# A change to a kernel

A Trainium2 kernel in Tile for eight cores. Each change is traced through the code before it is run; then its result is given, and at the end why.

## The inputs

From the reference program:

~~~python
kernel_name = 'mk_flamingo_gated_d2_seqx_r8_b66513'
~~~

The reference program's inputs, by name, type and shape, before any split over the cores:

~~~text
x: bfloat16 [4, 256, 512]
ctx_4096: bfloat16 [4, 64, 512]
g_xattn: bfloat16 [2]
g_ffn: bfloat16 [2]
L0_xattn_Wq: bfloat16 [512, 4096]
L0_xattn_bq: bfloat16 [4096]
L0_xattn_Wkv: bfloat16 [512, 2048]
L0_xattn_bkv: bfloat16 [2048]
L0_xattn_Wo: bfloat16 [4096, 512]
L0_xattn_bo: bfloat16 [512]
L0_ffn_w_gate_up: bfloat16 [2752, 512]
L0_ffn_w_down: bfloat16 [512, 1376]
L1_xattn_Wq: bfloat16 [512, 4096]
L1_xattn_Wk: bfloat16 [512, 1024]
L1_xattn_Wv: bfloat16 [512, 1024]
L1_xattn_Wo: bfloat16 [4096, 512]
L1_xattn_q_norm_w: bfloat16 [128]
L1_xattn_k_norm_w: bfloat16 [128]
L1_ffn_base_W: bfloat16 [512, 512]
L1_ffn_gate_W: bfloat16 [28, 512]
L1_ffn_lora_A: bfloat16 [28, 8, 512]
L1_ffn_lora_B: bfloat16 [28, 512, 8]
~~~

## The kernel

This version passes the check below.

~~~python
import math
from contextlib import ExitStack
from concourse import bass, mybir
from concourse.libnrt import (
    PhysicalAddress,
    get_dma_mask_from_physical,
    logical_to_physical_core_id,
)
from concourse.masks import make_identity
F32 = mybir.dt.float32
BF = mybir.dt.bfloat16
AF = mybir.ActivationFunctionType
OP = mybir.AluOpType
AX = mybir.AxisListType
PAIRS = ("core_a", "core_b")
ISQ = 128.0 ** -0.5
def input_shard_spec():
    return {
        "x": (PAIRS, None, None),
        "ctx_4096": (PAIRS, None, None),
        "L0_xattn_Wq": (None, "hbm"),
        "L0_xattn_bq": ("hbm",),
        "L0_xattn_Wo": ("hbm", None),
        "L1_xattn_Wq": (None, "hbm"),
        "L1_xattn_Wk": (None, "hbm"),
        "L1_xattn_Wv": (None, "hbm"),
        "L1_xattn_Wo": ("hbm", None),
    }
def _target(arm, rank):
    chip = arm.logical - arm.logical % 8
    dst = logical_to_physical_core_id(
        (chip + rank) % 128, arm.node_id_4, trn_type="TRN2"
    )
    mask = get_dma_mask_from_physical(arm.pa.phys, dst)
    return PhysicalAddress.from_phys(dst), mask
def kernel(tc, ins, outs):
    nc = tc.nc
    out = outs[0][:]
    ins = {k: v[:] for k, v in ins.items()}
    pid = nc.partition_id()
    par = pid % 2
    POOL = mybir.EngineType.Pool
    ET = mybir.EngineType
    with ExitStack() as es:
        cp = es.enter_context(tc.tile_pool(name="const", bufs=1))
        wp = es.enter_context(tc.tile_pool(name="wts", bufs=1))
        ap = es.enter_context(tc.tile_pool(name="acts", bufs=1))
        tp = es.enter_context(tc.tile_pool(name="tmp", bufs=3))
        pt = es.enter_context(
            tc.tile_pool(name="pt", bufs=1, space=bass.MemoryType.PSUM)
        )
        pa = es.enter_context(
            tc.tile_pool(name="pa", bufs=1, space=bass.MemoryType.PSUM)
        )
        ps_scope = ExitStack()
        ps = ps_scope.enter_context(
            tc.tile_pool(name="ps", bufs=4, space=bass.MemoryType.PSUM)
        )
        es.enter_context(tc.manual_schedule(engines={ET.PE, ET.Activation, ET.DVE, ET.Pool, ET.SP}))
        dve, act, pool, pe = nc.vector, nc.scalar, nc.gpsimd, nc.tensor
        def psum():
            return ps.tile([128, 512], F32, tag="s", name="ps_s")
        turn = {"t": 0, "a": 0}
        def bank(pool_, kind, which, shape, dt):
            if which is None:
                which = turn[kind]
                turn[kind] ^= 1
            return pool_.tile(shape, dt, tag=f"{kind}{which}", name=f"ps_{kind}{which}")
        def pst(n=1024, which=None, dt=BF):
            return bank(pt, "t", which, [128, n], dt)
        def acc(which=None):
            return bank(pa, "a", which, [128, 512], F32)
        def copy(eng, dst, src):
            return eng.copy(dst, src) if eng is act else eng.tensor_copy(dst, src)
        ld, ld2, ld3 = nc.sync.dma_start, nc.scalar.dma_start, nc.gpsimd.dma_start
        x_own = ap.tile([128, 512], BF, name="x_own")
        x_oth = ap.tile([128, 512], BF, name="x_oth")
        ctx = ap.tile([128, 512], BF, name="ctx")
        xin = ins["x"]
        ld2(out=x_oth[:], in_=xin[0, bass.ds(128 - par * 128, 128), :])
        act.preload_act_table_set("natural_log_exp_and_others")
        ld(out=x_own[:], in_=xin[0, bass.ds(par * 128, 128), :])
        ld(out=ctx[0:64, :], in_=ins["ctx_4096"][0])
        ld(out=ctx[64:128, :], in_=ins["ctx_4096"][0])
        def kin(w):
            return w.rearrange("(k p) n -> p k n", p=128)
        wk0 = wp.tile([128, 4, 512], BF, tag="wC", name="wk0")
        wv0 = wp.tile([128, 4, 512], BF, tag="wD", name="wv0")
        wkv = kin(ins["L0_xattn_Wkv"])
        ld(out=wk0[:], in_=wkv[:, :, bass.ds(par * 512, 512)])
        ld(out=wv0[:], in_=wkv[:, :, bass.ds(par * 512 + 1024, 512)])
        rows = cp.tile([32, 128], BF, name="rows")
        rows2 = cp.tile([32, 128], BF, name="rows2")
        dve.memset(rows[:], 0.0)
        dve.memset(rows2[:], 0.0)
        wq0 = wp.tile([128, 4, 2048], BF, tag="wA", name="wq0")
        wq0_d = kin(ins["L0_xattn_Wq"])
        for c in range(4):
            ld(out=wq0[:, :, c * 512:(c + 1) * 512], in_=wq0_d[:, :, c * 512:(c + 1) * 512])
        wo0 = wp.tile([128, 16, 512], BF, tag="wB", name="wo0")
        wo0_d = kin(ins["L0_xattn_Wo"])
        for c in range(4):
            ld(out=wo0[:, c * 4:c * 4 + 4, :], in_=wo0_d[:, c * 4:c * 4 + 4, :])
        wg = wp.tile([128, 6, 512], BF, tag="wA2", name="wg")
        wu = wp.tile([128, 6, 512], BF, tag="wU", name="wu")
        gu_d = ins["L0_ffn_w_gate_up"]
        for w, o in ((wg, 0), (wu, 1376)):
            ld(out=w[:, 0:5, :], in_=gu_d[bass.ds(par * 688 + o, 640), :].rearrange("(c p) h -> p c h", p=128))
            ld(out=w[0:48, 5, :], in_=gu_d[bass.ds(par * 688 + (o + 640), 48), :])
        wdn = wp.tile([128, 4, 688], BF, name="wdn")
        ld(out=wdn[:], in_=ins["L0_ffn_w_down"][:, bass.ds(par * 688, 688)].rearrange("(c p) i -> p c i", p=128))
        wgT = [wp.tile([128, 4, 688], BF, name=f"wgT{i}") for i in range(2)]
        wuT = [wp.tile([128, 4, 688], BF, name=f"wuT{i}") for i in range(2)]
        wdT = [wp.tile([128, 6, 512], BF, name=f"wdT{i}") for i in range(2)]
        ident = cp.tile([128, 128], BF, name="ident")
        make_identity(nc, ident[:])
        eps5 = cp.tile([128, 1], F32, name="eps5")
        dve.memset(eps5[:], 1e-5)
        eps6 = cp.tile([128, 1], F32, name="eps6")
        dve.memset(eps6[:], 1e-6)
        lisq = cp.tile([128, 1], F32, name="lisq")
        dve.memset(lisq[:], -0.5 * math.log(128.0))
        ones = cp.tile([128, 1], BF, name="ones")
        dve.memset(ones[:], 1.0)
        ld3(out=rows[16:20, :], in_=ins["L0_xattn_bkv"].rearrange("(h d) -> h d", d=128)[bass.ds(par * 4, 4), :])
        ld3(out=rows[20:24, :], in_=ins["L0_xattn_bkv"].rearrange("(h d) -> h d", d=128)[bass.ds(par * 4 + 8, 4), :])
        ld3(out=rows[0:16, :], in_=ins["L0_xattn_bq"].rearrange("(h d) -> h d", d=128))
        gates = cp.tile([128, 4], BF, name="gates")
        ld3(out=gates[:, 0:2], in_=ins["g_xattn"][None, :].broadcast_to([128, 2]))
        ld3(out=gates[:, 2:4], in_=ins["g_ffn"][None, :].broadcast_to([128, 2]))
        bo = cp.tile([128, 512], BF, name="bo")
        ld3(out=bo[:], in_=ins["L0_xattn_bo"][None, :].broadcast_to([128, 512]))
        ld3(out=rows2[0:1, :], in_=ins["L1_xattn_q_norm_w"][None, :])
        ld3(out=rows2[1:2, :], in_=ins["L1_xattn_k_norm_w"][None, :])
        recv_a = ap.tile([128, 512], BF, name="recv_a")
        recv_x = ap.tile([128, 4, 128], BF, name="recv_x")
        recv_b = ap.tile([128, 512], BF, name="recv_b")
        recv_f = [ap.tile([128, 8, 256], BF, name=f"recv_f{j}") for j in range(2)]
        for j in range(2):
            pool.memset(recv_f[j][:], 0.0)
        pool.memset(wdT[0][:, 5, :], 0.0)
        vz = ap.tile([128, 2, 512], BF, name="vz")
        pool.memset(vz[:], 0.0)
        wk1 = wp.tile([128, 4, 512], BF, tag="wC", name="wk1")
        wv1 = wp.tile([128, 4, 512], BF, tag="wD", name="wv1")
        wb = wp.tile([128, 4, 512], BF, name="wb")
        wq1 = wp.tile([128, 4, 2048], BF, tag="wB", name="wq1")
        wo1 = wp.tile([128, 16, 512], BF, tag="wA", name="wo1")
        la = wp.tile([112, 2, 512], BF, name="la")
        gw = wp.tile([28, 512], BF, name="gw")
        lbn = wp.tile([112, 128, 8], BF, tag="wU", name="lbn")
        lbp = wp.tile([112, 8, 128], BF, name="lbp")
        lb = wp.tile([112, 2, 512], BF, name="lb")
        def transpose4(dst, src, eng=dve):
            p = pst(512)
            for k in range(4):
                pe.transpose(p[:, k * 128:(k + 1) * 128], src[:, k * 128:(k + 1) * 128], ident[:])
            copy(eng, dst, p[:].rearrange("p (k t) -> p k t", k=4))
        def ln_stats(src, name):
            st = tp.tile([128, 6], F32, tag="bst", name="st_" + name)
            mv = tp.tile([128, 2], F32, tag="bmv", name="mv_" + name)
            rs = tp.tile([128, 1], F32, tag="brs", name="rs_" + name)
            dve.bn_stats(st[:], src)
            dve.bn_aggr(mv[:], st[:])
            act.activation(rs[:], mv[:, 1:2], AF.Ln, bias=eps5[:])
            act.activation(rs[:], rs[:], AF.Exp, scale=-0.5)
            return mv, rs
        def ln_apply(src, mv, rs, name):
            xl = tp.tile([128, 512], BF, tag="h", name="xl_" + name)
            dve.tensor_scalar(xl[:], src, mv[:, 0:1], rs[:], OP.subtract, OP.mult)
            return xl
        def layernorm(src, name):
            return ln_apply(src, *ln_stats(src, name), name)
        ctxT = ap.tile([128, 4, 128], BF, name="ctxT")
        xT = ap.tile([128, 4, 2, 128], BF, tag="xv", name="xT")
        s1 = ln_stats(x_oth[:], "x1")
        s0 = ln_stats(x_own[:], "x0")
        transpose4(ctxT[:], ctx)
        xl1 = ln_apply(x_oth[:], *s1, "x1")
        xl0 = ln_apply(x_own[:], *s0, "x0")
        transpose4(xT[:, :, 1, :], xl1)
        transpose4(xT[:, :, 0, :], xl0, act)
        bT_ps = pst(1024)
        pe.transpose(bT_ps[:, 0:32], rows[:], ident[0:32, 0:32])
        bT = cp.tile([128, 32], F32, name="bT")
        dve.tensor_copy(bT[:], bT_ps[:, 0:32])
        te = cp.tile([128, 4], F32, name="te")
        tg = cp.tile([128, 4], F32, name="tg")
        act.activation(te[:], gates[:], AF.Exp, scale=-2.0)
        dve.tensor_scalar(te[:], te[:], 1e30, 1.0, OP.min, OP.add)
        dve.reciprocal(te[:], te[:])
        dve.tensor_scalar(tg[:], te[:], 2.0, -1.0, OP.mult, OP.add)
        xb = ap.tile([128, 512], F32, name="xb")
        pool.tensor_scalar(xb[:], bo[:], tg[:, 0:1], None, OP.mult)
        pool.tensor_tensor(xb[:], xb[:], x_own[:], OP.add)
        kT0 = ap.tile([128, 4, 64], BF, name="kT0")
        vT0 = ap.tile([128, 4, 64], BF, name="vT0")
        for w, dst, bcol in ((wk0, kT0, 16), (wv0, vT0, 20)):
            p = acc()
            for h in range(4):
                for k in range(4):
                    pe.matmul(p[:, h * 64:(h + 1) * 64], w[:, k, h * 128:(h + 1) * 128],
                              ctxT[:, k, 0:64], start=k == 0, stop=k == 3)
            dve.tensor_tensor(
                dst[:], p[:, 0:256].rearrange("p (h t) -> p h t", h=4),
                bT[:, bcol:bcol + 4].unsqueeze(2).broadcast_to([128, 4, 64]), OP.add)
        qT0 = ap.tile([128, 16, 2, 128], BF, tag="q", name="qT0")
        vw = ap.tile([128, 8, 512], BF, tag="vo", name="vw")
        pT0 = ap.tile([128, 2, 8, 128], BF, tag="pk", name="pT0")
        def l0_q(t, eng):
            p = psum()
            for j in range(2):
                h = 2 * t + j
                for k in range(4):
                    pe.matmul(p[:, j * 256:(j + 1) * 256], wq0[:, k, h * 128:(h + 1) * 128],
                              xT[:, k, :, :], start=k == 0, stop=k == 3)
            for j in range(2):
                h = 2 * t + j
                src = p[:, j * 256:(j + 1) * 256].rearrange("p (b t) -> p b t", b=2)
                if eng is act:
                    act.activation(qT0[:, h, :, :], src, AF.Identity, bias=bT[:, h:h + 1])
                else:
                    dve.tensor_scalar(qT0[:, h, :, :], src, bT[:, h:h + 1], None, OP.add)
        def l0_vw(j, eng):
            p = psum()
            for i in range(2):
                pe.matmul(p[i * 64:(i + 1) * 64, :], vT0[:, j // 2, :], wo0[:, 2 * j + i, :], start=True, stop=True)
            copy(eng, vw[:, j, :], p[:])
        sc = {}
        def l0_s(blk, half):
            p = acc()
            for i in range(8):
                h = half * 8 + i
                pe.matmul(p[:, i * 64:(i + 1) * 64], qT0[:, h, blk, :], kT0[:, h // 4, :], start=True, stop=True)
            sc[blk, half] = p
        def l0_sa(blk, half):
            p3 = sc[blk, half][:].rearrange("p (h t) -> p h t", h=8)
            mx = tp.tile([128, 8], F32, tag="mx0", name="mx0")
            dve.tensor_reduce(mx[:], p3, AX.X, OP.max)
            sc[blk, half] = (p3, mx)
        def l0_se(blk, half):
            p3, mx = sc[blk, half]
            sb = tp.tile([128, 8, 64], F32, tag="f", name="sb0")
            dve.tensor_tensor(sb[:], p3, mx[:].unsqueeze(2).broadcast_to([128, 8, 64]), OP.subtract)
            e = tp.tile([128, 8, 64], BF, tag="e0", name="e0", bufs=2)
            act.activation(e[:], sb[:], AF.Exp, scale=ISQ)
            sc[blk, half] = e
        def l0_sb(blk, half):
            e = sc[blk, half]
            sm = tp.tile([128, 8], F32, tag="sm0", name="sm0")
            dve.tensor_reduce(sm[:], e[:], AX.X, OP.add)
            rc = tp.tile([128, 8], F32, tag="rc0", name="rc0")
            dve.reciprocal(rc[:], sm[:])
            pn = tp.tile([128, 8, 64], BF, tag="pn0", name="pn0", bufs=4)
            pool.tensor_tensor(pn[:], e[:], rc[:].unsqueeze(2).broadcast_to([128, 8, 64]), OP.mult)
            sc[blk, half] = pn
        def l0_sc(blk, half, eng):
            transpose4(pT0[:, blk, half * 4:half * 4 + 4, :], sc[blk, half][:].rearrange("p h t -> p (h t)"), eng)
        def l0_out(blk, last=True):
            p = acc()
            for j in range(8):
                pe.matmul(p[:], pT0[:, blk, j, :], vw[:, j, :], start=j == 0, stop=last and j == 7)
            return p
        for t, eng in enumerate((act, dve, act, dve)):
            l0_q(t, eng)
        l0_q(4, act)
        l0_s(1, 0)
        l0_s(0, 0)
        l0_sa(1, 0)
        l0_se(1, 0)
        l0_q(5, act)
        l0_sa(0, 0)
        l0_sb(1, 0)
        l0_q(6, act)
        l0_se(0, 0)
        l0_q(7, act)
        l0_sb(0, 0)
        with tc.collective(
            replica_groups=[list(range(8))],
            shared_outs=[recv_a[:], recv_x[:], recv_b[:], recv_f[0][:], recv_f[1][:], wgT[1][:], wuT[1][:], wdT[1][:]],
            sems=8,
        ) as cc:
            def send_partner(dst, src, slot):
                for arm in tc.SwitchCoreId([POOL]):
                    pa_, mask = _target(arm, (arm.logical % 8) ^ 1)
                    cc.remote_dma(dst, src, remote_sem=cc.sems[slot], pid=pa_.pnc, routing_id=pa_.rid, dma_engine_mask=mask)
            def recv(dst, slot):
                cc.wait_inc(cc.sems[slot], 16, acquire=[dst])
            def warm(n):
                p = psum()
                for _ in range(n):
                    pe.matmul(p[:], ident[:], vw[:, 0, :], start=True, stop=True)
            def t_tile():
                return ps.tile([128, 1024], BF, tag="s", name="ps_tt")
            def gu_transpose(src, dst, c, eng):
                p = t_tile()
                for i, n in ((0, 128), (1, 128 if c < 4 else 48)):
                    for k in range(4):
                        pe.transpose(p[:, (i * 4 + k) * 128:(i * 4 + k) * 128 + n], src[0:n, c + i, k * 128:(k + 1) * 128], ident[0:n, 0:n])
                if c < 4:
                    copy(eng, dst[:, :, c * 128:(c + 2) * 128].rearrange("p k (i t) -> p k i t", t=128),
                         p[:].rearrange("p (i k t) -> p k i t", k=4, t=128))
                else:
                    copy(eng, dst[:, :, 512:640], p[:, 0:512].rearrange("p (k t) -> p k t", t=128))
                    copy(eng, dst[:, :, 640:688], p[:, 512:1024].rearrange("p (k t) -> p k t", t=128)[:, :, 0:48])
            def dn_transpose(c, eng):
                p = t_tile()
                for i, n in ((0, 128), (1, 128 if c < 4 else 48)):
                    for k in range(4):
                        o = (c + i) * 128
                        pe.transpose(p[0:n, (i * 4 + k) * 128:(i * 4 + k + 1) * 128], wdn[:, k, o:o + n], ident[:])
                if c < 4:
                    copy(eng, wdT[0][:, c:c + 2, :].rearrange("p c t -> p (c t)"), p[:])
                else:
                    copy(eng, wdT[0][:, 4, :], p[:, 0:512])
                    return copy(eng, wdT[0][0:48, 5, :], p[0:48, 512:1024])
            l0_vw(0, act)
            l0_vw(1, act)
            l0_s(1, 1)
            l0_s(0, 1)
            l0_vw(2, act)
            l0_sa(1, 1)
            l0_se(1, 1)
            l0_sc(1, 0, act)
            l0_vw(3, act)
            l0_sa(0, 1)
            l0_sb(1, 1)
            l0_vw(4, act)
            l0_vw(5, act)
            l0_se(0, 1)
            l0_sb(0, 1)
            gu_transpose(wg, wgT[0], 0, act)
            l0_vw(6, dve)
            l0_sc(1, 1, dve)
            l0_vw(7, act)
            gu_transpose(wg, wgT[0], 4, dve)
            gu_transpose(wg, wgT[0], 2, act)
            l0_sc(0, 0, dve)
            p1 = l0_out(1)
            snd_a = ap.tile([128, 512], BF, tag="snd", name="snd_a")
            act.copy(snd_a[:], p1[:])
            send_partner(recv_a[:], snd_a[:], 0)
            recv(recv_a[:], 0)
            send_partner(wgT[1][:], wgT[0][:], 4)
            recv(wgT[1][:], 4)
            l0_sc(0, 1, dve)
            p0 = l0_out(0, last=False)
            gu_transpose(wu, wuT[0], 0, act)
            pe.matmul(p0[:], ident[:], recv_a[:], start=False, stop=True)
            x2 = ap.tile([128, 512], F32, tag="r24", name="x2")
            dve.scalar_tensor_tensor(x2[:], p0[:], tg[:, 0:1], xb[:], OP.mult, OP.add)
            gu_transpose(wu, wuT[0], 2, act)
            s2 = ln_stats(x2[:], "x2")
            gu_transpose(wu, wuT[0], 4, dve)
            act.preload_act_table_set("silu_and_others")
            xl2 = ln_apply(x2[:], *s2, "x2")
            send_partner(wuT[1][:], wuT[0][:], 5)
            recv(wuT[1][:], 5)
            dn_transpose(0, act)
            dn_transpose(2, act)
            x2T = ap.tile([128, 4, 128], BF, tag="x24", name="x2T")
            transpose4(x2T[:], xl2)
            hT = ap.tile([128, 12, 128], BF, name="hT")
            def ffn0_g(half, c0, c1):
                pg, pu = psum(), psum()
                for w, p in ((wgT[half], pg), (wuT[half], pu)):
                    for c in range(c0, c1):
                        n = 128 if c < 5 else 48
                        for k in range(4):
                            pe.matmul(p[0:n, (c - c0) * 128:(c - c0 + 1) * 128], w[:, k, c * 128:c * 128 + n], x2T[:, k, :],
                                      start=k == 0, stop=k == 3)
                for a, b, n in ((c0, min(c1, 5), 128),) + (((5, 6, 48),) if c1 == 6 else ()):
                    sl = slice((a - c0) * 128, (b - c0) * 128)
                    sg = tp.tile([128, 512], F32, tag="f", name="sg")
                    act.activation(sg[0:n, sl], pg[0:n, sl], AF.Silu)
                    dve.tensor_tensor(hT[0:n, half * 6 + a:half * 6 + b, :].rearrange("p c t -> p (c t)"), sg[0:n, sl], pu[0:n, sl], OP.mult)
            wd_last = dn_transpose(4, dve)
            ffn0_g(0, 0, 3)
            send_partner(wdT[1][:], wdT[0][:], 6)
            recv(wdT[1][:], 6)
            for w, n in ((wk1, "L1_xattn_Wk"), (wv1, "L1_xattn_Wv")):
                for k in range(4):
                    w_ = ld(out=w[:, k, :], in_=kin(ins[n])[:, k, :])
                    if w is wk1 and k == 0:
                        tc.add_manual_dep(w_.ins, wd_last.ins.name,
                                          mybir.DependencyInfo(mybir.DependencyClass.Sync, mybir.DependencyReason.DATA),
                                          reason="the transposed FFN0 weights go first")
            for q in range(4):
                ld(out=lbn[q * 28:(q + 1) * 28, :, :], in_=ins["L1_ffn_lora_B"][:, q * 128:(q + 1) * 128, :])
            for i in range(2):
                ld(out=la[:, i, :], in_=ins["L1_ffn_lora_A"].rearrange("e r d -> (e r) d")[i * 112:(i + 1) * 112, :])
            ld(out=gw[:], in_=ins["L1_ffn_gate_W"])
            pool.tensor_copy(lbp[:], lbn[:].rearrange("e o r -> e r o"))
            for c in range(4):
                ld(out=wb[:, c, :], in_=ins["L1_ffn_base_W"].rearrange("(c p) d -> p c d", p=128)[:, c, :])
            wq1_d = kin(ins["L1_xattn_Wq"])
            for c in range(4):
                for k in range(4):
                    ld(out=wq1[:, k, c * 512:(c + 1) * 512], in_=wq1_d[:, k, c * 512:(c + 1) * 512])
            wo1_d = kin(ins["L1_xattn_Wo"])
            for c in range(16):
                ld(out=wo1[:, c, :], in_=wo1_d[:, c, :])
            for i in range(2):
                for q in range(4):
                    ld(out=lb[:, i, q * 128:(q + 1) * 128], in_=lbp[q * 28 + i * 14:q * 28 + i * 14 + 14, :, :])
            ffn0_g(0, 3, 6)
            ffn0_g(1, 0, 3)
            ffn0_g(1, 3, 6)
            act.preload_act_table_set("natural_log_exp_and_others")
            py = acc()
            for half in range(2):
                for c in range(6):
                    n = 128 if c < 5 else 48
                    pe.matmul(py[:], hT[0:n, half * 6 + c, :], wdT[half][0:n, c, :], start=half == 0 and c == 0, stop=half == 1 and c == 5)
            x3 = ap.tile([128, 512], F32, name="x3")
            dve.scalar_tensor_tensor(x3[:], py[:], tg[:, 2:3], x2[:], OP.mult, OP.add)
            b2 = pst(1024)
            pe.transpose(b2[:, 0:32], rows2[:], ident[0:32, 0:32])
            wqk = cp.tile([128, 1], F32, name="wqk")
            kT1 = ap.tile([128, 4, 384], BF, tag="pk", name="kT1")
            v1 = ap.tile([128, 2, 512], BF, tag="xv", name="v1")
            def kv_mm(srcT, which):
                pk, pv = psum(), psum()
                for p, w in ((pk, wk1), (pv, wv1)):
                    for k in range(4):
                        pe.matmul(p[:], srcT[:, k, :], w[:, k, :], start=k == 0, stop=k == 3)
                return pk, pv
            def kv_a(pkv, which):
                pk, pv = pkv
                ksq = tp.tile([128, 512], F32, tag="f", name="ksq")
                act.activation(ksq[:], pk[:], AF.Square)
                if which == 2:
                    act.copy(vz[0:64, 0, :], pv[0:64, :])
                    act.copy(vz[64:128, 1, :], pv[64:128, :])
                else:
                    act.copy(v1[:, which, :], pv[:])
                ss = tp.tile([128, 4], F32, tag="kss", name="kss")
                dve.tensor_reduce(ss[:], ksq[:].rearrange("p (h d) -> p h d", h=4), AX.X, OP.add)
                rk = tp.tile([128, 4], F32, tag="rk", name="rk")
                act.activation(rk[:], ss[:], AF.Ln, bias=eps6[:], scale=1.0 / 128)
                act.activation(rk[:], rk[:], AF.Exp, scale=-0.5)
                kn = tp.tile([128, 512], BF, tag="h", name="kn")
                dve.tensor_tensor(kn[:].rearrange("p (h d) -> p h d", h=4), pk[:].rearrange("p (h d) -> p h d", h=4),
                                  rk[:].unsqueeze(2).broadcast_to([128, 4, 128]), OP.mult)
                return kn
            def kv_b(kn, which):
                p = pst(512)
                for h in range(4):
                    pe.transpose(p[:, h * 128:(h + 1) * 128], kn[:, h * 128:(h + 1) * 128], ident[:])
                p3 = p[:].rearrange("p (h t) -> p h t", h=4)
                if which == 2:
                    dve.tensor_scalar(kT1[:, :, 0:64], p3[:, :, 0:64], wqk[:], None, OP.mult)
                    dve.tensor_scalar(kT1[:, :, 320:384], p3[:, :, 0:64], wqk[:], None, OP.mult)
                else:
                    o = 64 + which * 128
                    dve.tensor_scalar(kT1[:, :, o:o + 128], p3, wqk[:], None, OP.mult)
            wbT = wp.tile([128, 4, 4, 128], BF, name="wbT")
            laT = wp.tile([128, 4, 252], BF, name="laT")
            def wb_transpose(c, eng):
                p = t_tile()
                for i in range(2):
                    for k in range(4):
                        pe.transpose(p[:, (i * 4 + k) * 128:(i * 4 + k + 1) * 128], wb[:, c + i, k * 128:(k + 1) * 128], ident[:])
                copy(eng, wbT[:, :, c:c + 2, :].rearrange("p k i t -> p i k t"), p[:].rearrange("p (i k t) -> p i k t", i=2, k=4))
            def la_transpose(eng):
                p = pst(1024)
                for src, n, o in ((la[:, 0, :], 112, 0), (la[:, 1, :], 112, 112), (gw[:], 28, 224)):
                    for k in range(4):
                        pe.transpose(p[:, k * 252 + o:k * 252 + o + n], src[:, k * 128:(k + 1) * 128], ident[0:n, 0:n])
                act.activation(laT[:].rearrange("p k n -> p (k n)"), p[:, 0:1008], AF.Copy, scale=2.0)
            wb_transpose(0, act)
            pk = kv_mm(ctxT, 2)
            s3 = ln_stats(x3[:], "x3")
            xl3 = ln_apply(x3[:], *s3, "x3")
            x3T = ap.tile([128, 4, 128], BF, name="x3T")
            b2s = cp.tile([128, 2], F32, name="b2s")
            dve.tensor_copy(b2s[:], b2[:, 0:2])
            dve.tensor_tensor(wqk[:], b2s[:, 0:1], b2s[:, 1:2], OP.mult)
            la_transpose(act)
            transpose4(x3T[:], xl3)
            send_partner(recv_x[:], x3T[:], 1)
            kn2 = kv_a(pk, 2)
            pk = kv_mm(x3T, 0)
            kn0 = kv_a(pk, 0)
            kv_b(kn2, 2)
            qT1 = ap.tile([128, 2, 16, 128], BF, tag="q", name="qT1")
            rq = ap.tile([128, 2, 16], F32, name="rq")
            sqs = {}
            def l1_q(blk, g, srcT, p=None, eng=None):
                p = p or psum()
                for j in range(4):
                    h = g * 4 + j
                    for k in range(4):
                        pe.matmul(p[:, j * 128:(j + 1) * 128], wq1[:, k, h * 128:(h + 1) * 128], srcT[:, k, :],
                                  start=k == 0, stop=k == 3)
                dst = qT1[:, blk, g * 4:g * 4 + 4, :].rearrange("p h t -> p (h t)")
                copy(eng or (act, dve)[g % 2], dst, p[:])
                sq = tp.tile([128, 512], BF, tag="qsq", name="qsq", bufs=6)
                pool.tensor_tensor(sq[:], dst, dst, OP.mult)
                sqs[blk, g] = sq
            def l1_rq(blk, g0, g1, prs=None):
                prs = prs or pst(512, None, F32)
                for g in range(g0, g1):
                    for j in range(4):
                        o = (g - g0) * 4 + j
                        pe.matmul(prs[:, o:o + 1], sqs[blk, g][:, j * 128:(j + 1) * 128], ones[:], start=True, stop=True)
                r = rq[:, blk, g0 * 4:g1 * 4]
                act.activation(r, prs[:, 0:(g1 - g0) * 4], AF.Ln, bias=eps6[:], scale=1.0 / 128)
                act.activation(r, r, AF.Exp, bias=lisq[:], scale=-0.5)
            wb_transpose(2, act)
            l1_q(0, 0, x3T)
            l1_q(0, 1, x3T)
            kv_b(kn0, 0)
            recv(recv_x[:], 1)
            pk = kv_mm(recv_x, 1)
            kn1 = kv_a(pk, 1)
            l1_q(1, 0, recv_x)
            l1_q(1, 1, recv_x)
            kv_b(kn1, 1)
            oT1 = ap.tile([128, 2, 16, 128], BF, tag="vo", name="oT1")
            units = [(blk, g, jj) for blk in (1, 0) for g in range(4) for jj in range(2)]
            st = {}
            def at_a(u):
                blk, g, jj = units[u]
                h0 = g * 4 + jj * 2
                if u < 2:
                    p = [psum()[:, 0:320] for _ in range(2)]
                else:
                    p2 = ps2.tile([128, 2, 512], F32, tag="s2", name="ps_s2")
                    p = [p2[:, i, 0:320] for i in range(2)]
                m2 = tp.tile([128, 2], F32, tag="m2", name="m2")
                for i in range(2):
                    o = 64 if i == 0 else 0
                    pe.matmul(p[i], qT1[:, blk, h0 + i, :], kT1[:, g, o:o + 320], start=True, stop=True)
                if u < 2:
                    for i in range(2):
                        dve.tensor_reduce(m2[:, i:i + 1], p[i], AX.X, OP.max)
                else:
                    dve.tensor_reduce(m2[:], p2[:, :, 0:320], AX.X, OP.max)
                st[u] = [p, m2]
            def at_e(u):
                blk, g, jj = units[u]
                h0 = g * 4 + jj * 2
                p, m2 = st[u]
                pr = tp.tile([128, 2, 320], BF, tag="pr", name="pr", bufs=4)
                nb = tp.tile([128, 2], F32, tag="nb", name="nb")
                sm = tp.tile([128, 2], F32, tag="sm", name="sm")
                dve.scalar_tensor_tensor(nb[:], m2[:], -1.0, rq[:, blk, h0:h0 + 2], OP.mult, OP.mult)
                for i in range(2):
                    act.activation(pr[:, i, :], p[i], AF.Exp, bias=nb[:, i:i + 1],
                                   scale=rq[:, blk, h0 + i:h0 + i + 1], accum_out=sm[:, i:i + 1])
                st[u] = [pr, sm]
            def at_r(u):
                rc = tp.tile([128, 2], F32, tag="rc", name="rc")
                dve.reciprocal(rc[:], st[u][1][:])
                st[u].append(rc)
            def at_n(u):
                pr, _, rc = st[u]
                for i, eng in enumerate((pool if 1 < u < 14 else dve, dve)):
                    eng.tensor_scalar(pr[:, i, :], pr[:, i, :], rc[:, i:i + 1], None, OP.mult)
            def at_b(u):
                pr = st[u][0][:].rearrange("p i k -> p (i k)")
                p = pst(640, 0) if u < n - 2 else ps2.tile([128, 2048], BF, tag="s2", name="ps_t2")
                for dcol, scol in ((0, 0), (128, 384), (256, 128), (384, 512), (512, 256)):
                    pe.transpose(p[:, dcol:dcol + 128], pr[:, scol:scol + 128], ident[:])
                pT = tp.tile([128, 640], BF, tag="pT", name="pT")
                dve.tensor_copy(pT[:], p[:, 0:640])
                st[u] = pT
            po = {}
            def at_c(u):
                blk, g, jj = units[u]
                pT = st.pop(u)
                if jj == 0:
                    po[blk, g] = acc(1) if g % 2 == 0 else pst(512, 1, F32)
                if u == n - 1:
                    po[blk, g] = acc(1)
                o = po[blk, g][:, jj * 256:(jj + 1) * 256]
                gs = slice(g * 128, (g + 1) * 128)
                pe.matmul(o, v1[:, 0, gs], pT[:, 0:256], start=True, stop=False, skip_group_check=True)
                pe.matmul(o, v1[:, 1, gs], pT[:, 256:512], start=False, stop=False, skip_group_check=True)
                for i in range(2):
                    pe.matmul(o[:, i * 128:(i + 1) * 128], vz[:, i, gs], pT[:, 512:640], start=False, stop=True,
                              skip_group_check=True)
                if u >= n - 2:
                    h0 = g * 4 + jj * 2
                    copy((act, dve)[jj], oT1[:, blk, h0:h0 + 2, :].rearrange("p h t -> p (h t)"), o)
                elif jj == 1:
                    act.copy(oT1[:, blk, g * 4:g * 4 + 4, :].rearrange("p h t -> p (h t)"), po[blk, g][:])
            outp = {}
            def at_d(u):
                blk, g, jj = units[u]
                if blk not in outp:
                    outp[blk] = acc(0)
                p = outp[blk]
                for h in range(g * 4 + jj * 2, g * 4 + jj * 2 + 2):
                    pe.matmul(p[:], oT1[:, blk, h, :], wo1[:, h, :], start=h == 0, stop=h == 15)
            snd_b = ap.tile([128, 512], BF, tag="snd", name="snd_b")
            n = len(units)
            l1_q(1, 2, recv_x, acc(0))
            l1_rq(1, 0, 1)
            at_a(0)
            l1_rq(1, 1, 2)
            at_e(0)
            at_a(1)
            at_e(1)
            l1_q(1, 3, recv_x, acc(1))
            at_r(0)
            at_n(0)
            l1_q(0, 2, x3T, acc(0))
            at_b(0)
            ps_scope.close()
            ps2 = es.enter_context(tc.tile_pool(name="ps2", bufs=2, space=bass.MemoryType.PSUM))
            for u in range(n - 1):
                if u + 2 < n:
                    at_a(u + 2)
                at_r(u + 1)
                if u == 11:
                    act.copy(snd_b[:], outp[1][:])
                    send_partner(recv_b[:], snd_b[:], 2)
                    recv(recv_b[:], 2)
                    x3b = ap.tile([128, 512], F32, name="x3b")
                if u + 2 < n:
                    at_e(u + 2)
                at_n(u + 1)
                if u >= 4 and u != 11:
                    at_d(u - 4)
                if u == 1:
                    l1_q(0, 3, x3T, pst(512, 1, F32), act)
                if u >= 1:
                    at_c(u - 1)
                if u >= 1:
                    at_b(u)
                if u == 10:
                    at_d(7)
                if u == 0:
                    l1_rq(1, 2, 4, acc(0))
                if u == 2:
                    l1_rq(0, 0, 4, acc(0))
            pool.tensor_scalar(x3b[:], recv_b[:], tg[:, 1:2], None, OP.mult)
            pool.tensor_tensor(x3b[:], x3b[:], x3[:], OP.add)
            at_d(n - 5)
            at_b(n - 1)
            at_c(n - 2)
            at_d(n - 4)
            at_c(n - 1)
            at_d(n - 3)
            at_d(n - 2)
            at_d(n - 1)
            q0 = outp[0]
            def warm4(n, b):
                p = acc(b)
                for _ in range(n):
                    pe.matmul(p[:], ident[:], wo1[:, 0, :], start=True, stop=True)
            x4 = ap.tile([128, 512], F32, tag="r24", name="x4")
            sx = tp.tile([128, 1], F32, tag="sx", name="sx")
            nmu = tp.tile([128, 1], F32, tag="nmu", name="nmu")
            dve.scalar_tensor_tensor(x4[:], q0[:], tg[:, 1:2], x3b[:], OP.mult, OP.add, accum_out=sx[:])
            warm4(5, 1)
            dve.tensor_scalar(nmu[:], sx[:], -1.0 / 512, None, OP.mult)
            xl4 = tp.tile([128, 512], BF, tag="h", name="xl4")
            dve.tensor_scalar(xl4[:], x4[:], nmu[:], None, OP.add)
            sv = tp.tile([128, 1], F32, tag="sv", name="sv")
            jk = tp.tile([128, 512], F32, tag="f", name="jk")
            act.activation(jk[:], x4[:], AF.Square, bias=nmu[:], accum_out=sv[:])
            rs4 = tp.tile([128, 1], F32, tag="rs4", name="rs4")
            act.activation(rs4[:], sv[:], AF.Ln, bias=eps5[:], scale=1.0 / 512)
            act.activation(rs4[:], rs4[:], AF.Exp, scale=-0.5)
            rh = tp.tile([128, 3], F32, tag="rh", name="rh")
            x4T = ap.tile([128, 4, 128], BF, tag="x24", name="x4T")
            transpose4(x4T[:], xl4)
            dve.tensor_scalar(rh[:, 0:1], rs4[:], 0.5, None, OP.mult)
            dve.tensor_scalar(rh[:, 1:2], rs4[:], -0.5, None, OP.mult)
            dve.tensor_scalar(rh[:, 2:3], rs4[:], tg[:, 3:4], None, OP.mult)
            warm4(2, 1)
            pl, pf = acc(0), pst(512, None, F32)
            for o, n in ((224, 28), (0, 224)):
                for k in range(4):
                    pe.matmul(pl[:, o:o + n], x4T[:, k, :], laT[:, k, o:o + n], start=k == 0, stop=k == 3)
            for k in range(4):
                pe.matmul(pf[:], x4T[:, k, :], wbT[:, k, :, :].rearrange("p c t -> p (c t)"), start=k == 0, stop=k == 3)
            lg = pl[:, 224:252]
            m8 = tp.tile([128, 8], F32, tag="m8", name="m8")
            dve.max(m8[:], lg)
            nm = tp.tile([128, 1], F32, tag="nm", name="nm")
            dve.tensor_scalar(nm[:], m8[:, 0:1], rh[:, 1:2], None, OP.mult)
            ex = tp.tile([128, 28], F32, tag="ex", name="ex")
            act.activation(ex[:], lg, AF.Exp, bias=nm[:], scale=rh[:, 0:1])
            gm = tp.tile([128, 28], F32, tag="gm", name="gm")
            gs_ = tp.tile([128, 1], F32, tag="gs", name="gs")
            dve.scalar_tensor_tensor(gm[:], lg, m8[:, 1:2], ex[:], OP.is_ge, OP.mult, accum_out=gs_[:])
            hl = tp.tile([128, 28, 8], BF, tag="hl", name="hl")
            dve.tensor_tensor(hl[:], pl[:, 0:224].rearrange("p (e r) -> p e r", r=8),
                              gm[:].unsqueeze(2).broadcast_to([128, 28, 8]), OP.mult)
            hlT = tp.tile([112, 2, 128], BF, tag="hlT", name="hlT")
            warm4(2, 1)
            gr = tp.tile([128, 1], F32, tag="gr", name="gr")
            dve.reciprocal(gr[:], gs_[:])
            dve.tensor_tensor(gr[:], gr[:], rh[:, 2:3], OP.mult)
            p = pst(512)
            hl2 = hl[:].rearrange("p e r -> p (e r)")
            for i in range(2):
                pe.transpose(p[0:112, i * 128:(i + 1) * 128], hl2[:, i * 112:(i + 1) * 112], ident[:])
            dve.tensor_copy(hlT[:], p[0:112, 0:256].rearrange("p (i t) -> p i t", i=2))
            base = ap.tile([128, 512], F32, tag="snd", name="base")
            dve.scalar_tensor_tensor(base[:], pf[:], rh[:, 2:3], x4[:], OP.mult, OP.add)
            y = [ap.tile([128, 256], BF, name=f"y{j}") for j in range(2)]
            for j in range(2):
                p = ps2.tile([128, 2, 512], F32, tag="s2", name="ps_y")
                for i in range(2):
                    pe.matmul(p[:, 0, 0:256], hlT[:, i, :], lb[:, i, j * 256:(j + 1) * 256], start=i == 0, stop=i == 1)
                dve.scalar_tensor_tensor(y[j][:], p[:, 0, 0:256], gr[:], base[:, j * 256:(j + 1) * 256], OP.mult, OP.add)
            of = out.rearrange("b s d -> (b s) d").rearrange("(r p) d -> p r d", p=128)
            for j in range(2):
                for arm in tc.SwitchCoreId([POOL]):
                    me = arm.logical % 8
                    if me == 0:
                        cc.wait_inc(cc.sems[(3, 7)[j]], 7 * 8, acquire=[recv_f[j][:]])
                    else:
                        pa_, mask = _target(arm, 0)
                        engs = [e for e in range(16) if mask >> e & 1][:8]
                        cc.remote_dma(recv_f[j][:, me, :], y[j][:], remote_sem=cc.sems[(3, 7)[j]], pid=pa_.pnc, routing_id=pa_.rid,
                                      dma_engine_mask=sum(1 << e for e in engs))
                sl = slice(j * 256, (j + 1) * 256)
                nc.scalar.dma_start(out=of[:, 0, sl], in_=y[j][:])
                nc.sync.dma_start(out=of[:, 1:8, sl], in_=recv_f[j][:, 1:8, :])
~~~

## The check

Each version is built for the chip and then run in the instruction-level simulator with its race detector on. The run must end, and the outputs must be finite and agree with the reference within bounds. A version can fail by a data race, a semaphore race, a deadlock, NaN or inf, wrong values, a read of memory that it has not written, or a refusal by the build. The simulator fills memory that was never written with NaN and refuses most reads of bytes that still belong to an earlier tile. Tile gives a tile its slot at its first write; tiles of one tag take their slots in the order in which the code first writes them, while other ready work may be reordered; a deadlock over slots is found when the kernel is built.

## Change 1, to the kernel above

~~~diff
--- before.py
+++ after.py
@@ -120,6 +120,8 @@
         dve.memset(eps6[:], 1e-6)
         lisq = cp.tile([128, 1], F32, name="lisq")
         dve.memset(lisq[:], -0.5 * math.log(128.0))
+        l128 = cp.tile([128, 1], F32, name="l128")
+        dve.memset(l128[:], -math.log(128.0))
         ones = cp.tile([128, 1], BF, name="ones")
         dve.memset(ones[:], 1.0)
         ld3(out=rows[16:20, :], in_=ins["L0_xattn_bkv"].rearrange("(h d) -> h d", d=128)[bass.ds(par * 4, 4), :])
@@ -133,7 +135,7 @@
         ld3(out=rows2[0:1, :], in_=ins["L1_xattn_q_norm_w"][None, :])
         ld3(out=rows2[1:2, :], in_=ins["L1_xattn_k_norm_w"][None, :])
         recv_a = ap.tile([128, 512], BF, name="recv_a")
-        recv_x = ap.tile([128, 4, 128], BF, name="recv_x")
+        xs = [ap.tile([128, 520], BF, name=f"xs{i}") for i in range(2)]
         recv_b = ap.tile([128, 512], BF, name="recv_b")
         recv_f = [ap.tile([128, 8, 256], BF, name=f"recv_f{j}") for j in range(2)]
         for j in range(2):
@@ -277,8 +279,8 @@
         l0_sb(0, 0)
         with tc.collective(
             replica_groups=[list(range(8))],
-            shared_outs=[recv_a[:], recv_x[:], recv_b[:], recv_f[0][:], recv_f[1][:], wgT[1][:], wuT[1][:], wdT[1][:]],
-            sems=8,
+            shared_outs=[recv_a[:], xs[1][:], recv_b[:], recv_f[0][:], recv_f[1][:], wgT[1][:], wuT[1][:], wdT[1][:]],
+            sems=9,
         ) as cc:
             def send_partner(dst, src, slot):
                 for arm in tc.SwitchCoreId([POOL]):
@@ -413,7 +415,8 @@
                     n = 128 if c < 5 else 48
                     pe.matmul(py[:], hT[0:n, half * 6 + c, :], wdT[half][0:n, c, :], start=half == 0 and c == 0, stop=half == 1 and c == 5)
             x3 = ap.tile([128, 512], F32, name="x3")
-            dve.scalar_tensor_tensor(x3[:], py[:], tg[:, 2:3], x2[:], OP.mult, OP.add)
+            sx3 = tp.tile([128, 1], F32, tag="sx", name="sx3")
+            dve.scalar_tensor_tensor(x3[:], py[:], tg[:, 2:3], x2[:], OP.mult, OP.add, accum_out=sx3[:])
             b2 = pst(1024)
             pe.transpose(b2[:, 0:32], rows2[:], ident[0:32, 0:32])
             wqk = cp.tile([128, 1], F32, name="wqk")
@@ -433,12 +436,16 @@
                     act.copy(vz[0:64, 0, :], pv[0:64, :])
                     act.copy(vz[64:128, 1, :], pv[64:128, :])
                 else:
-                    act.copy(v1[:, which, :], pv[:])
+                    act.activation(v1[:, which, :], pv[:], AF.Copy, scale=ns[which][:, 0:1])
                 ss = tp.tile([128, 4], F32, tag="kss", name="kss")
                 dve.tensor_reduce(ss[:], ksq[:].rearrange("p (h d) -> p h d", h=4), AX.X, OP.add)
                 rk = tp.tile([128, 4], F32, tag="rk", name="rk")
-                act.activation(rk[:], ss[:], AF.Ln, bias=eps6[:], scale=1.0 / 128)
-                act.activation(rk[:], rk[:], AF.Exp, scale=-0.5)
+                if which == 2:
+                    act.activation(rk[:], ss[:], AF.Ln, bias=eps6[:], scale=1.0 / 128)
+                    act.activation(rk[:], rk[:], AF.Exp, scale=-0.5)
+                else:
+                    act.activation(rk[:], ss[:], AF.Ln, bias=eps6[:], scale=ns[which][:, 1:2])
+                    act.activation(rk[:], rk[:], AF.Exp, bias=ns[which][:, 2:3], scale=-0.5)
                 kn = tp.tile([128, 512], BF, tag="h", name="kn")
                 dve.tensor_tensor(kn[:].rearrange("p (h d) -> p h d", h=4), pk[:].rearrange("p (h d) -> p h d", h=4),
                                   rk[:].unsqueeze(2).broadcast_to([128, 4, 128]), OP.mult)
@@ -456,32 +463,50 @@
                     dve.tensor_scalar(kT1[:, :, o:o + 128], p3, wqk[:], None, OP.mult)
             wbT = wp.tile([128, 4, 4, 128], BF, name="wbT")
             laT = wp.tile([128, 4, 252], BF, name="laT")
-            def wb_transpose(c, eng):
+            def wb_transpose(c):
                 p = t_tile()
                 for i in range(2):
                     for k in range(4):
                         pe.transpose(p[:, (i * 4 + k) * 128:(i * 4 + k + 1) * 128], wb[:, c + i, k * 128:(k + 1) * 128], ident[:])
+                return p
+            def wb_evac(p, c, eng):
                 copy(eng, wbT[:, :, c:c + 2, :].rearrange("p k i t -> p i k t"), p[:].rearrange("p (i k t) -> p i k t", i=2, k=4))
-            def la_transpose(eng):
-                p = pst(1024)
+            def la_transpose():
+                p = pa.tile([128, 1024], BF, tag="a1", name="ps_la")
                 for src, n, o in ((la[:, 0, :], 112, 0), (la[:, 1, :], 112, 112), (gw[:], 28, 224)):
                     for k in range(4):
                         pe.transpose(p[:, k * 252 + o:k * 252 + o + n], src[:, k * 128:(k + 1) * 128], ident[0:n, 0:n])
+                return p
+            def la_evac(p):
                 act.activation(laT[:].rearrange("p k n -> p (k n)"), p[:, 0:1008], AF.Copy, scale=2.0)
-            wb_transpose(0, act)
-            pk = kv_mm(ctxT, 2)
-            s3 = ln_stats(x3[:], "x3")
-            xl3 = ln_apply(x3[:], *s3, "x3")
-            x3T = ap.tile([128, 4, 128], BF, name="x3T")
+            x3T, recv_x = [t[:, 0:512].rearrange("p (k t) -> p k t", k=4) for t in xs]
+            ns = [t[:, 512:520].bitcast(F32) for t in xs]
+            nmu3 = tp.tile([128, 1], F32, tag="nmu", name="nmu3")
+            dve.tensor_scalar(nmu3[:], sx3[:], -1.0 / 512, None, OP.mult)
+            xl3 = tp.tile([128, 512], BF, tag="h", name="xl3")
+            dve.tensor_scalar(xl3[:], x3[:], nmu3[:], None, OP.add)
+            sv3 = tp.tile([128, 1], F32, tag="sv", name="sv3")
+            jk3 = tp.tile([128, 512], F32, tag="f", name="jk3")
+            act.activation(jk3[:], x3[:], AF.Square, bias=nmu3[:], accum_out=sv3[:])
+            lv3 = tp.tile([128, 1], F32, tag="lv", name="lv3")
+            act.activation(lv3[:], sv3[:], AF.Ln, bias=eps5[:], scale=1.0 / 512)
+            act.activation(ns[0][:, 0:1], lv3[:], AF.Exp, scale=-0.5)
+            act.activation(ns[0][:, 1:2], lv3[:], AF.Exp, bias=l128[:], scale=-1.0)
+            wb_ps = wb_transpose(0)
+            la_ps = la_transpose()
+            transpose4(x3T, xl3)
+            dve.tensor_scalar(ns[0][:, 2:3], lv3[:], -0.5, None, OP.mult)
+            dve.tensor_scalar(ns[0][:, 3:4], lv3[:], -0.5, lisq[:], OP.mult, OP.add)
+            send_partner(xs[1][:], xs[0][:], 1)
             b2s = cp.tile([128, 2], F32, name="b2s")
             dve.tensor_copy(b2s[:], b2[:, 0:2])
             dve.tensor_tensor(wqk[:], b2s[:, 0:1], b2s[:, 1:2], OP.mult)
-            la_transpose(act)
-            transpose4(x3T[:], xl3)
-            send_partner(recv_x[:], x3T[:], 1)
+            wb_evac(wb_ps, 0, act)
+            pk = kv_mm(ctxT, 2)
             kn2 = kv_a(pk, 2)
             pk = kv_mm(x3T, 0)
             kn0 = kv_a(pk, 0)
+            la_evac(la_ps)
             kv_b(kn2, 2)
             qT1 = ap.tile([128, 2, 16, 128], BF, tag="q", name="qT1")
             rq = ap.tile([128, 2, 16], F32, name="rq")
@@ -505,13 +530,13 @@
                         o = (g - g0) * 4 + j
                         pe.matmul(prs[:, o:o + 1], sqs[blk, g][:, j * 128:(j + 1) * 128], ones[:], start=True, stop=True)
                 r = rq[:, blk, g0 * 4:g1 * 4]
-                act.activation(r, prs[:, 0:(g1 - g0) * 4], AF.Ln, bias=eps6[:], scale=1.0 / 128)
-                act.activation(r, r, AF.Exp, bias=lisq[:], scale=-0.5)
-            wb_transpose(2, act)
+                act.activation(r, prs[:, 0:(g1 - g0) * 4], AF.Ln, bias=eps6[:], scale=ns[blk][:, 1:2])
+                act.activation(r, r, AF.Exp, bias=ns[blk][:, 3:4], scale=-0.5)
+            wb_evac(wb_transpose(2), 2, act)
             l1_q(0, 0, x3T)
             l1_q(0, 1, x3T)
             kv_b(kn0, 0)
-            recv(recv_x[:], 1)
+            recv(xs[1][:], 1)
             pk = kv_mm(recv_x, 1)
             kn1 = kv_a(pk, 1)
             l1_q(1, 0, recv_x)
@@ -599,11 +624,11 @@
             l1_q(1, 2, recv_x, acc(0))
             l1_rq(1, 0, 1)
             at_a(0)
-            l1_rq(1, 1, 2)
             at_e(0)
             at_a(1)
+            l1_q(1, 3, recv_x, acc(1))
+            l1_rq(1, 1, 2)
             at_e(1)
-            l1_q(1, 3, recv_x, acc(1))
             at_r(0)
             at_n(0)
             l1_q(0, 2, x3T, acc(0))
@@ -624,6 +649,8 @@
                 at_n(u + 1)
                 if u >= 4 and u != 11:
                     at_d(u - 4)
+                if u == n - 2:
+                    at_d(n - 5)
                 if u == 1:
                     l1_q(0, 3, x3T, pst(512, 1, F32), act)
                 if u >= 1:
@@ -635,10 +662,11 @@
                 if u == 0:
                     l1_rq(1, 2, 4, acc(0))
                 if u == 2:
-                    l1_rq(0, 0, 4, acc(0))
+                    l1_rq(0, 0, 3, acc(0))
+                if u == 5:
+                    l1_rq(0, 3, 4, pst(512, 1, F32))
             pool.tensor_scalar(x3b[:], recv_b[:], tg[:, 1:2], None, OP.mult)
             pool.tensor_tensor(x3b[:], x3b[:], x3[:], OP.add)
-            at_d(n - 5)
             at_b(n - 1)
             at_c(n - 2)
             at_d(n - 4)
@@ -710,16 +738,19 @@
                     pe.matmul(p[:, 0, 0:256], hlT[:, i, :], lb[:, i, j * 256:(j + 1) * 256], start=i == 0, stop=i == 1)
                 dve.scalar_tensor_tensor(y[j][:], p[:, 0, 0:256], gr[:], base[:, j * 256:(j + 1) * 256], OP.mult, OP.add)
             of = out.rearrange("b s d -> (b s) d").rearrange("(r p) d -> p r d", p=128)
-            for j in range(2):
-                for arm in tc.SwitchCoreId([POOL]):
-                    me = arm.logical % 8
-                    if me == 0:
+            cols = [slice(j * 256, (j + 1) * 256) for j in range(2)]
+            for arm in tc.SwitchCoreId([POOL, ET.SP]):
+                me = arm.logical % 8
+                if me == 0:
+                    for j in range(2):
+                        nc.sync.dma_start(out=of[:, 0, cols[j]], in_=y[j][:])
+                    for j in range(2):
                         cc.wait_inc(cc.sems[(3, 7)[j]], 7 * 8, acquire=[recv_f[j][:]])
-                    else:
-                        pa_, mask = _target(arm, 0)
-                        engs = [e for e in range(16) if mask >> e & 1][:8]
-                        cc.remote_dma(recv_f[j][:, me, :], y[j][:], remote_sem=cc.sems[(3, 7)[j]], pid=pa_.pnc, routing_id=pa_.rid,
-                                      dma_engine_mask=sum(1 << e for e in engs))
-                sl = slice(j * 256, (j + 1) * 256)
-                nc.scalar.dma_start(out=of[:, 0, sl], in_=y[j][:])
-                nc.sync.dma_start(out=of[:, 1:8, sl], in_=recv_f[j][:, 1:8, :])
+                        nc.sync.dma_start(out=of[:, 1:8, cols[j]], in_=recv_f[j][:, 1:8, :])
+                else:
+                    pa_, mask = _target(arm, 0)
+                    engs = [e for e in range(16) if mask >> e & 1][:8]
+                    for j in range(2):
+                        cc.remote_dma(recv_f[j][:, me, :], y[j][:], remote_sem=cc.sems[(3, 7)[j]], local_sem=cc.sems[8], pid=pa_.pnc,
+                                      routing_id=pa_.rid, dma_engine_mask=sum(1 << e for e in engs))
+                    cc.wait_inc(cc.sems[8], 16, acquire_for_writing=[y[0][:], y[1][:]], block_collective=True)
~~~

### Trace

1. The diff, in order.
 - New constant `l128` [128,1] F32 = -ln 128.
 - `recv_x` becomes `xs[0]`, `xs[1]`, [128,520] BF; `shared_outs` takes `xs[1][:]`; `sems` goes from 8 to 9.
 - The x3 instruction gains `accum_out=sx3` (tag `sx`).
 - `kv_a` scales v by `ns[which][:,0:1]` and k through `ns` columns 1 and 2.
 - `wb_transpose`/`la_transpose` split into transpose and evacuation; `la_ps` goes to PSUM tag `a1`.
 - x3 is only centred (`nmu3`, `sv3`, `lv3`; tags `nmu`, `sv`, `lv`, `f`, `h`); `ns[0]` holds four statistics; the send moves earlier.
 - `l1_rq` uses `ns[blk]` columns 1 and 3; `l1_q(1,3)` moves before `l1_rq(1,1,2)`; `at_d(n-5)` enters the loop at u=14; blk 0's `l1_rq` splits at u=2 and u=5 (tag `t1`).
 - Output: one switch over Pool and SP; only core 0 writes `out`; the others wait on `sems[8]`.

2. Algebra. Let c = x3-mu and r = rsqrt(var+eps). The code gives `lv3` = Ln(sv/512+eps5) = -2 ln r. Column 0 is exp(-0.5·lv) = r. Column 1 is exp(-lv - ln 128) = r²/128. Column 2 is -0.5·lv = ln r, and column 3 is ln r - 0.5·ln 128.
 For k, the true vector is r·k', so the mean square is ss·r²/128: Ln with scale column 1 and bias eps6, then Exp with bias column 2, gives r·rsqrt(ms+eps6), applied to raw k'. For q, column 3 adds the 128^-0.5 that `lisq` used to add. v is scaled by r. No L1 projection bias appears in the printed code. The context path (which=2) keeps 1/128 and unscaled v, as `ctxT` is unchanged. `at_e` multiplies both max and scores by the new `rq`. The values agree.

3. Bytes of `xs`. `t[:, 512:520].bitcast(F32)` starts at byte 1024, a multiple of 4, and is 16 bytes: four floats. Are all written before the send? `transpose4(x3T, xl3)` fills 0:512; ACT writes columns 0 and 1; DVE writes 2 and 3; all precede `send_partner(xs[1][:], xs[0][:], 1)`. For `xs[1]`, the partner sends all 520 columns and `recv(xs[1][:], 1)` acquires the whole tile before `kv_mm(recv_x, 1)`, `kv_a(pk,1)` and every `l1_rq(1,...)`. `kv_a` names `ns` before its definition, but its first call comes later. Nothing unwritten is read.

4. Legality. `scalar_tensor_tensor` with a PSUM input, SBUF second input and accumulator already appears for x4. `activation` takes [128,1] pointer operands for scale and bias by the Trainium skill's ScalarE page, for F32 SBUF data here. `AF.Copy` with pointer scale and no bias: that page lists scale as immediate or pointer; whether the builder treats Copy apart is not printed. `tensor_scalar(..., -0.5, lisq[:], mult, add)` mixes an immediate and a pointer, one scalar each. Square, Ln, Exp and Copy were already used after this preload.

5. PSUM tag `a1` for `la_ps`. Is it still held? Default `acc()` calls run: kv0 a0, a1; `l0_s(1,0)` a0, `l0_s(0,0)` a1; `l0_s(1,1)` a0, `l0_s(0,1)` a1; `l0_out(1)` a0; `l0_out(0)` a1; `py` a0. The last a1 tile, `p0`, is last read by the x2 instruction, long before. [128,1024] BF is 2048 bytes, one bank. `la_evac` precedes the next a1 user, `l1_q(1,3,...,acc(1))`. No cycle.

6. The `t` tags with one flip fewer. `b2` takes some tX and is read later at `b2s`. Between them only `transpose4(x3T, xl3)` takes a `t` tile, and it gets the other one. Then `kv_b(kn2)` takes tX, after `b2s` has been issued. Had la stayed on `pst`, the transpose would have landed on tX before `b2s`; the move to `a1` prevents that.

7. Tag `s`, 4 slots. `wb_ps` holds one; `wb_evac(wb_ps,0,act)` comes before `kv_mm`. Each `kv_mm` takes two, read fully in the following `kv_a`. `at_a(0)` and `at_a(1)` take two each; `at_e(0)` now directly follows `at_a(0)`. At most four are live; `ps_scope.close()` comes after `at_e(1)`.

8. Tag `qsq`, 6 slots. First writes: (0,0),(0,1),(1,0),(1,1),(1,2),(1,3),(0,2),(0,3). At (1,3), six exist at most. The seventh, (0,2), comes after `l1_rq(1,0,1)` and `l1_rq(1,1,2)`, which free (1,0) and (1,1). Does it need (0,0)'s slot, read only at u=2? Slots come from a free pool, so any freed one serves. (0,3) at u=1 follows `l1_rq(1,2,4)` at u=0. The new split keeps (0,3) until u=5; no later `qsq` tile exists.

9. `rq` before use. Unit 0 and 1 need g0, done. Unit 2 (`at_e(2)`, u=0) needs g1: `l1_rq(1,1,2)` ran before the loop. Blk 0: `at_e(8)` at u=6 needs g0, done at u=2; units 12,13 (g2) likewise; unit 14 (g3) has `at_e(14)` at u=12, after u=5.
 At u=5, is t1 busy? g1 used it in `at_c(2)` (u=3) and `at_c(3)` (u=4, with its copy). At u=5 `at_c(4)` uses acc(1) for g2. g3 opens t1 at u=7. Free.
 acc(0): `l1_q(1,2)`, `l1_q(0,2)`, u=0, u=2, then `outp[1]` at u=4. In order.

10. `at_d(11)` at u=14 follows `at_d(10)`; unit 11 was copied to `oT1` by `at_c(11)` at u=12. The heads still accumulate in order from h=0 to h=15. `n` is still 16 there; it is rebound only in the tail.

11. Temporaries: `sx`, `nmu`, `sv` are reused by the tail after their x3 readers; `xl3` and `kn2`, `kn0`, `kn1` rotate over three `h` slots with readers issued in time. SBUF growth is under 200 bytes per partition.

12. Output. Senders 1..7 each send two DMAs on 8 engines. The receiver's 7*8=56 per half shows each DMA adds 8, so `sems[8]` gets 8+8=16, the value waited for; index 8 fits `sems=9`. On core 0 nothing increments or waits on `sems[8]`. Core 0's SP sends row 0 from y without the remote wait, and rows 1:8 after each `wait_inc` acquiring `recv_f[j]`; Tile carries that Pool-to-SP order inside the arm. Can core 0's wait starve? The senders' waits are on their own DMAs, so no cycle.
 Cores 1..7 no longer write `out`. Earlier they wrote zeros from `recv_f` in rows 1:8 save remote rows they never received, so only core 0's copy could have matched. The internals of `block_collective` are not printed.

13. Weighing. No fault was followed to a failure. The riskiest new access is the use of partner statistics in `ns[1]`, closed by `recv(xs[1][:], 1)` over the whole 520-column tile. Remaining doubt lies with the builder's view of the Pool-and-SP switch and of pointer-scale Copy. The forecast is that the version passes.

Verdict before the run: it passes the check (chance of passing: 77 in 100).

### Result

The version produced NaN or inf.

~~~text
concourse.bass_interp.WorkerFailure: Worker process crashed during simulation: 5 (exit code 1), 7 (exit code 1), 8 (exit code 1)
Worker 5 raised bass_rust.NonfiniteError: xs0_190 has 4 nan elements, 0.006009615384615385%
(The other workers' errors are in this exception's `raised`, and on stderr.)
~~~

## Trying a fix

The message counts 4 NaN among 128*520 = 66560 elements of `xs0`, which is 0.0060096 percent, so the whole tile was read as BF. Only `send_partner(xs[1][:], xs[0][:], 1)` reads it so. Columns 512:520 hold four floats per partition, written through `bitcast(F32)`. Read as BF, each float becomes two elements, and one of them is its low mantissa half. Those bits are arbitrary: of 512 halves about one in 256 has all eight exponent bits set, so about two nonfinite ones are expected and four is no surprise. The floats themselves are likely finite. The change's BF declaration of `xs` set this off. A repair must send the bytes as F32. An F32 tile gives source, destination and shared output that type; the vectors keep a BF view.

~~~diff
--- before.py
+++ after.py
@@ -136,5 +136,5 @@
         ld3(out=rows2[1:2, :], in_=ins["L1_xattn_k_norm_w"][None, :])
         recv_a = ap.tile([128, 512], BF, name="recv_a")
-        xs = [ap.tile([128, 520], BF, name=f"xs{i}") for i in range(2)]
+        xs = [ap.tile([128, 260], F32, name=f"xs{i}") for i in range(2)]
         recv_b = ap.tile([128, 512], BF, name="recv_b")
         recv_f = [ap.tile([128, 8, 256], BF, name=f"recv_f{j}") for j in range(2)]
@@ -480,6 +480,6 @@
             def la_evac(p):
                 act.activation(laT[:].rearrange("p k n -> p (k n)"), p[:, 0:1008], AF.Copy, scale=2.0)
-            x3T, recv_x = [t[:, 0:512].rearrange("p (k t) -> p k t", k=4) for t in xs]
-            ns = [t[:, 512:520].bitcast(F32) for t in xs]
+            x3T, recv_x = [t[:, 0:256].bitcast(BF).rearrange("p (k t) -> p k t", k=4) for t in xs]
+            ns = [t[:, 256:260] for t in xs]
             nmu3 = tp.tile([128, 1], F32, tag="nmu", name="nmu3")
             dve.tensor_scalar(nmu3[:], sx3[:], -1.0 / 512, None, OP.mult)
~~~

The tile keeps 1040 bytes per partition and every offset. Read as F32, each pair of finite BF values takes its exponent from the upper one, so it stays finite, and the statistics are read as real floats. The new risk is `bitcast` from F32 to the narrower BF, a direction not used before, under a rearrange and as a matmul operand. The output switch over Pool and SP may hide a later fault. A pass is more likely than not. Chance of passing: 79 in 100.

The patched version passed the check.

The pass confirms that declaring and sending `xs` as F32 clears the finiteness error, and that BF views of F32 tiles build. The patch only quiets the check: bytes, offsets and arithmetic are as before, nothing is given up, and no chip ran it. "A repair must send the bytes as F32" is too strong: sending the statistics apart, from an F32 tile of their own, would also do. The two hunks were not tested separately.

## Why change 1 failed

The runs fit one rule: a value is judged finite in the dtype of the view through which it is read, here the send's, not in the one in which it was written. An fp32 NaN needs all eight exponent bits set. They lie in the upper half of the word, so a pair of finite bf16 values never forms one. The send takes `xs[0][:]` with no bitcast, so its view has the tile's declared dtype, and the patch changed both; the test goes by the view.

Before the change `recv_x` and `x3T` were bf16 tiles holding bf16 values only, and the fp32 statistics stayed on their own core.

On a chip the send is a same-dtype byte copy and the statistics are read as fp32, so only the checker objects.

The trace in hindsight. Step 3 stopped short. It established that the view is "16 bytes: four floats" and who writes them, then closed with "Nothing unwritten is read". Those statements hold, but the step did not ask whether the written bytes are also finite in the dtype the next reader uses. The declaration says `BF`, the view says `bitcast(F32)`, and the send takes `xs[0][:]` with no bitcast. Step 13 repeated the gap by calling the partner statistics closed by `recv`, and its forecast of a pass was false.

Step 12 is also wrong on mechanism. In core 0's arm `cc.wait_inc` executes nothing on Pool, so there is no "Pool-to-SP order"; SP's own reads of the acquired `recv_f[j]` wait for the count. Only the senders' `block_collective=True` wait runs on Pool. The claim that on core 0 nothing increments or waits on `sems[8]` overlooks the join after the switch, which pads an arm that announces less up to the largest count, and the end of the kernel, which waits for every announced count. Neither caused this failure. Step 13's doubts, the switch and the pointer-scale Copy, are settled for this check by the pass: the patched version keeps both.

To carry over. When a change packs fp32 values into a bf16 tile through a bitcast, check every read or send that covers the packed columns in the dtype of its own view, which is the tile's declared dtype only where it takes no bitcast: through a bf16 view the low halves can read as NaN in the simulator, while bf16 pairs of finite values held in an fp32 tile cannot.
